# A change to a kernel

A Trainium2 kernel in raw Bass. Each change is traced through the code before it is run; then its result is given, and at the end why.

## The kernel

This version passes the check below.

~~~python
from contextlib import ExitStack
import numpy as np
import concourse.bass as bass
from concourse import mybir
F32 = mybir.dt.float32
F32R = mybir.dt.float32r
I32 = mybir.dt.int32
ALU = mybir.AluOpType
ACT = mybir.ActivationFunctionType
TABLES = 26
FEATURES = TABLES + 1
SLOTS = 32
COLUMNS = 14
PAIR_PARTS = 4
HOT = (0, 2, 3, 1, 7, 13, 16, 19, 21, 23, 25)
HOT_PARTS = (10, 10, 10, 8, 8, 8, 8, 8, 8, 8, 8)
STEPS = ((0, 8, 2), (0, 0, 8), (1, 8, 2), (1, 0, 8), (2, 8, 2), (2, 0, 8)) + tuple((n, 0, 8) for n in range(3, len(HOT)))
STEP_PARTS = 8
GATHERED = tuple(i for i in range(TABLES) if i not in HOT)
UNIT, BLOCK = 32, 64
TOGETHER = 4
GROUPS = len(GATHERED) // TOGETHER
SINGLE = len(GATHERED) % TOGETHER
UNITS_PER_TILE = 4
PASSES = 1 + UNITS_PER_TILE
GATHERS = PASSES * GROUPS
TURN_EARLY = {5 + p: p for p in range(9)}
EARLY = len(TURN_EARLY)
WARM = (4, 4, 4, 2)
FEATURE_OF = (0, *(1 + i for i in HOT), *(1 + i for i in GATHERED))
def pair_places():
    for k in range(4):
        for g in range(SLOTS):
            for i in range(PAIR_PARTS):
                c = 4 * i + k
                if g >= FEATURES or c >= COLUMNS:
                    yield 32 * k + g, i, None, False
                elif c + 1 <= g <= c + 13:
                    yield 32 * k + g, i, (c, g), False
                elif c + COLUMNS < FEATURES and g != c + COLUMNS:
                    yield 32 * k + g, i, (min(g, c + COLUMNS), max(g, c + COLUMNS)), True
                else:
                    yield 32 * k + g, i, None, False
FREE_ROWS = ((27, 5, 0, 4), (59, 5, 0, 4), (91, 5, 0, 3), (123, 3, 0, 3), (64, 64, 3, 1))
def dense_places():
    return [(p, i) for row, rows, part, parts in FREE_ROWS for p in range(row, row + rows) for i in range(part, part + parts)]
def pieces():
    whole = [(n * BLOCK, BLOCK) for n in range(7)]
    return whole + [(7 * BLOCK, UNIT), (7 * BLOCK + UNIT, UNIT)]
PIECES = pieces()
def pieces_through(sample):
    return sum(first + count <= sample for first, count in PIECES)
def pass_of(u):
    return PASSES * (u // UNITS_PER_TILE) + 1 + u % UNITS_PER_TILE
def dlrm_program(nc, ids, gathered_tables, hot_ids, hot_tables, dense_t, w_pairs, w_again, w2, columns, last_rows, late_rows, y):
    dim, batch = dense_t.shape
    P = 128
    tiles, units, blocks = batch // P, batch // UNIT, batch // BLOCK
    tile_blocks, quads = P // BLOCK, BLOCK // 4
    hidden1, hidden2 = w_pairs.shape[2], w2.shape[1]
    n1, n2 = hidden1 // P, hidden2 // P
    n_hot = len(HOT)
    table_ring, ids_ring, rows_ring = 5, 5, 9
    passes = tiles * PASSES
    n_steps = len(STEPS)
    hot_list = [(n, c) for n, (of, first, count) in enumerate(STEPS) for c in range(count)]
    act_share = [i for i, (n, c) in enumerate(hot_list) if c == 5]
    assert GROUPS == SINGLE == 3 and hidden1 == 512 and 1 + n_hot + len(GATHERED) == FEATURES
    with ExitStack() as ctx:
        def sbuf(name, shape, dt=F32):
            return ctx.enter_context(nc.sbuf_tensor(name, shape, dt))
        def psum(name, shape):
            return ctx.enter_context(nc.psum_tensor(name, shape, F32))
        def sem(name):
            return ctx.enter_context(nc.semaphore(name))
        ids_sb = sbuf("ids_sb", [P, tiles + 1, GATHERS], I32)
        row_at = sbuf("row_at", [P, tiles, GATHERS], I32)
        rows = sbuf("rows", [P, rows_ring, GROUPS, dim])
        dense_sb = sbuf("dense_sb", [P, batch])
        features_t = sbuf("features_t", [P, batch, SLOTS])
        pairs = sbuf("pairs", [P, 2, 2, PAIR_PARTS, P])
        late_sb = sbuf("late_sb", [P, PAIR_PARTS], I32)
        w_pairs_sb = sbuf("w_pairs_sb", [P, PAIR_PARTS, hidden1])
        w_again_sb = sbuf("w_again_sb", [P, PAIR_PARTS, hidden1])
        w2_sb = sbuf("w2_sb", [P, n1, hidden2])
        b1_sb = sbuf("b1_sb", [P, n1])
        last_rows_sb = sbuf("last_rows_sb", [P, 2, hidden2])
        hidden1_t = sbuf("hidden1_t", [P, n1, P])
        biased2 = sbuf("biased2", [P, hidden2])
        weighed2 = sbuf("weighed2", [P, 2, hidden2])
        ones = sbuf("ones", [1, P])
        y_columns = sbuf("y_columns", [P, tiles])
        y_rows = sbuf("y_rows", [tiles, P])
        ident = sbuf("ident", [P, P])
        row_ids = sbuf("row_ids", [P, 2, max(HOT_PARTS)])
        hot_ids_sb = sbuf("hot_ids_sb", [P, ids_ring, batch], I32)
        table_sb = sbuf("table_sb", [P, table_ring, STEP_PARTS * dim])
        table_hi = sbuf("table_hi", [P, 3, STEP_PARTS * dim], F32R)
        table_lo = sbuf("table_lo", [P, 3, STEP_PARTS * dim], F32R)
        distance = sbuf("distance", [P, 2, batch])
        one_hot = sbuf("one_hot", [P, 2, STEP_PARTS, batch], F32R)
        turn_ps = psum("turn_ps", [P, 2, 512])
        gram_ps = psum("gram_ps", [P, 2, quads, 2 * SLOTS])
        layer1_ps = psum("layer1_ps", [P, 512])
        layer2_ps = psum("layer2_ps", [P, 512])
        ids_in, dense_in, rows_found = sem("ids_in"), sem("dense_in"), sem("rows_found")
        hot_ids_in = [sem(f"hot_ids_in{n}") for n in range(n_hot)]
        hot_in = [sem(f"hot_in{n}") for n in range(n_steps)]
        weights_in, pair_weights_in = sem("weights_in"), sem("pair_weights_in")
        w_summed, start_zeroed = sem("w_summed"), sem("start_zeroed")
        ones_made = sem("ones_made")
        ident_zeroed, ident_made, row_ids_made = sem("ident_zeroed"), sem("ident_made"), sem("row_ids_made")
        hi_made, hi_banked, lo_made, distance_made = sem("hi_made"), sem("hi_banked"), sem("lo_made"), sem("distance_made")
        one_hot_dve, one_hot_act = sem("one_hot_dve"), sem("one_hot_act")
        step_used, hot_placed = sem("step_used"), sem("hot_placed")
        dense_joined = [sem(f"dense_joined{t}") for t in range(tiles)]
        rows_in = [sem(f"rows_in{p}") for p in range(passes)]
        first_ids_in = sem("first_ids_in")
        last_rows_in = sem("last_rows_in")
        turned, placed = sem("turned"), sem("placed")
        dense_placed = sem("dense_placed")
        gram_done, pairs_act, pairs_dve, folded = sem("gram_done"), sem("pairs_act"), sem("pairs_dve"), sem("folded")
        layer1_done, layer1_out = sem("layer1_done"), sem("layer1_out")
        layer2_done, layer2_biased = sem("layer2_done"), sem("layer2_biased")
        y_out, y_turned, y_copied, y_stored = sem("y_out"), sem("y_turned"), sem("y_copied"), sem("y_stored")
        n_pair_loads, n_other_loads = 2, 4
        first_gathered = 1 + n_hot
        flat_features = features_t[:, :, :].rearrange("p b s -> p (b s)")
        def samples_of(p):
            t, h = p // PASSES, p % PASSES - 1
            return (t * P, P) if h < 0 else (t * P + h * UNIT, UNIT)
        def pass_columns(p):
            first, size = samples_of(p)
            slots_of = slice(first_gathered, first_gathered + SINGLE) if size == P else slice(first_gathered + SINGLE, FEATURES)
            return features_t[:, first:first + size, slots_of]
        def turned_pass(p):
            first, size = samples_of(p)
            return turn_ps[:, p % 2, 0:P * GROUPS].rearrange("p (b s) -> p b s", b=size)
        last_turned = turn_ps[:, passes % 2, 0:UNIT * TOGETHER].rearrange("p (b s) -> p b s", s=TOGETHER)
        def pair_block(n, j, k):
            count = len(range(k, COLUMNS, 4))
            first, size = PIECES[n]
            b, nq = first % P + j, size // 4
            at = 2 * COLUMNS * (j % 2)
            src = gram_ps[32 * j:32 * j + FEATURES, n % 2, 0:nq, at:at + 2 * COLUMNS].rearrange("p q (h c) -> p q h c", h=2)
            src = src[:, :, :, k:k + 4 * (count - 1) + 1:4].rearrange("p q h i -> p h i q")
            return pairs[32 * k:32 * k + FEATURES, first // P % 2, :, 0:count, b:b + 4 * (nq - 1) + 1:4], src
        def quadrants_of_act(n):
            return (0,) if n == 7 else (0, 1)
        def hot_bank(n):
            return gram_ps[:, (n + n_hot) % 2, 0:quads // 2, :].rearrange("p q c -> p (q c)")
        banks = [layer1_ps[:, :], layer2_ps[:, :], gram_ps[:, 0, quads // 2:, :].rearrange("p q c -> p (q c)")]
        banked = [(n, c, min(count - c, 4)) for n, (of, first, count) in enumerate(STEPS) for c in range(0, count, 4)]
        def banked_before(n):
            return len([at for at in banked if at[0] < n])
        def columns_of(c, count):
            return slice(c * dim, (c + count) * dim)
        def row_id(n, c):
            of, first, count = STEPS[n]
            return row_ids[:, int(HOT_PARTS[of] != STEP_PARTS), first + c:first + c + 1]
        def last_of_table(n):
            return n + 1 == n_steps or STEPS[n + 1][0] != STEPS[n][0]
        def steps_through(table):
            return len([at for at in STEPS if at[0] <= table])
        def one_hot_at(i):
            n, c = hot_list[i]
            return one_hot[:, n % 2, c, :]
        def parts_made(n, of_act):
            return len([i for i, (m, c) in enumerate(hot_list) if m < n and (i in act_share) == of_act])
        layer1_at = [layer1_ps[:, m * P:(m + 1) * P] for m in range(n1)]
        layer2_at = [layer2_ps[:, h * hidden2:(h + 1) * hidden2] for h in range(2)]
        spare = gram_ps[:, 1, quads // 2:quads // 2 + 2, :].rearrange("p q c -> p (q c)")
        last_layer1_at = [layer1_ps[:, 0:P], turn_ps[:, 0, 0:P], turn_ps[:, 1, 0:P], spare]
        y_rows_at = layer1_ps[0:tiles, P:2 * P]
        def table_of(n):
            of, first, count = STEPS[n]
            at = (sum(HOT_PARTS[:of]) + first) * dim
            return hot_tables[:, at:at + count * dim]
        with nc.Block() as block:
            @block.sync
            def _(sp):
                sp.dma_start(ids_sb[:, 0:2, :], ids[:, 0:2, :]).then_inc(first_ids_in, 16)
                for n, (of, first, count) in enumerate(STEPS):
                    if n == 2:
                        sp.wait_ge(hot_in[0], 16)
                    if of != STEPS[n - 1][0] or n == 0:
                        if of >= ids_ring:
                            sp.wait_ge(one_hot_dve, parts_made(steps_through(of - ids_ring), False))
                            sp.wait_ge(one_hot_act, parts_made(steps_through(of - ids_ring), True))
                        sp.dma_start(hot_ids_sb[:, of % ids_ring, :], hot_ids[of:of + 1, :].broadcast_to([P, batch])).then_inc(hot_ids_in[of], 16)
                    if n >= table_ring:
                        sp.wait_ge(lo_made, banked_before(n - table_ring + 1))
                    if n >= 2:
                        sp.dma_start(table_sb[:, n % table_ring, 0:count * dim], table_of(n)).then_inc(hot_in[n], 16)
                    if n == 3:
                        sp.dma_start(ids_sb[:, 2:, :], ids[:, 2:, :]).then_inc(ids_in, 16)
                sp.dma_start(dense_sb[:, :], dense_t).then_inc(dense_in, 16)
                sp.dma_start(w_pairs_sb[:, :, :], w_pairs).then_inc(pair_weights_in, 16)
                sp.dma_start(w_again_sb[:, :, :], w_again).then_inc(pair_weights_in, 16)
                sp.dma_start(w2_sb[:, :, :], w2.rearrange("(c p) n -> p c n", p=P)).then_inc(weights_in, 16)
                sp.dma_start(last_rows_sb[:, :, :], last_rows.broadcast_to([P, 2, hidden2])).then_inc(weights_in, 16)
                sp.dma_start(b1_sb[:, :], columns).then_inc(weights_in, 16)
                sp.dma_start(late_sb[:, :], late_rows).then_inc(weights_in, 16)
                def join_dense(t):
                    at = 0
                    for row, rows, part, parts in FREE_ROWS:
                        sp.dma_start(pairs[row:row + rows, t % 2, 0, part:part + parts, :],
                                     dense_t[at:at + rows * parts, t * P:(t + 1) * P].rearrange("(r i) b -> r i b", i=parts)
                                     ).then_inc(dense_joined[t], 16)
                        at += rows * parts
                sp.wait_ge(start_zeroed, 4)
                join_dense(0)
                join_dense(1)
                for t in range(tiles - 2):
                    sp.wait_ge(layer1_done, (t + 1) * n1)
                    join_dense(t + 2)
                sp.wait_ge(y_copied, 1)
                sp.dma_start(y.rearrange("(t p) o -> t (p o)", p=P), y_rows[:, :]).then_inc(y_stored, 16)
                sp.wait_ge(y_stored, 16)
            @block.gpsimd
            def _(pool):
                nc.gpsimd.memset(ident[:, :], 0.0).then_inc(ident_zeroed, 1)
                for kind, parts in enumerate((STEP_PARTS, max(HOT_PARTS))):
                    nc.gpsimd.iota(row_ids[:, kind, 0:parts], pattern=[[1, parts]], base=0, channel_multiplier=parts,
                                   allow_small_or_imprecise_dtypes=True).then_inc(row_ids_made, 1)
                pool.wait_ge(ident_zeroed, 1)
                nc.gpsimd.affine_select(out=ident[:, :], in_=ident[:, :], compare_op=ALU.not_equal, fill=1.0,
                                        base=0, pattern=[[-1, P]], channel_multiplier=1).then_inc(ident_made, 1)
                for t in range(tiles):
                    pool.wait_ge(rows_found, 1 + min(t, 1))
                    for h in range(PASSES):
                        p = PASSES * t + h
                        if rows_ring <= p < rows_ring + EARLY:
                            pool.wait_ge(step_used, [n for n, early in TURN_EARLY.items() if early == p - rows_ring][0] + 1)
                        elif p >= rows_ring + EARLY:
                            pool.wait_ge(turned, p - rows_ring - EARLY + 1)
                        for m in range(GROUPS):
                            at = h * GROUPS + m
                            pool.indirect_dma_start(rows[:, p % rows_ring, m, :], None, gathered_tables,
                                                    bass.IndirectOffsetOnAxis(ap=row_at[:, t, at:at + 1], axis=0)
                                                    ).then_inc(last_rows_in if t == tiles - 1 and at == GATHERS - 1
                                                               else rows_in[p], 16)
            @block.scalar
            def _(act):
                act.dma_start(table_sb[:, 0, 0:STEPS[0][2] * dim], table_of(0)).then_inc(hot_in[0], 16)
                act.dma_start(table_sb[:, 1, :], table_of(1)).then_inc(hot_in[1], 16)
                def place_pass(p):
                    if p >= EARLY:
                        act.wait_ge(turned, p - EARLY + 1)
                    else:
                        act.wait_ge(step_used, [n for n, early in TURN_EARLY.items() if early == p][0] + 1)
                    act.copy(pass_columns(p), turned_pass(p)).then_inc(placed, 1)
                def place_last_pass():
                    p, most = passes - 1, TOGETHER * (GROUPS - 1)
                    act.wait_ge(turned, p - EARLY + 1)
                    act.copy(pass_columns(p)[:, :, 0:most], turned_pass(p)[:, :, 0:most]).then_inc(placed, 1)
                    act.wait_ge(turned, p - EARLY + 2)
                    act.copy(pass_columns(p)[:, :, most:], last_turned).then_inc(placed, 1)
                def act_part(n):
                    at = [hot_list[i][0] for i in act_share].index(n)
                    return at, act_share[at]
                def distance_part(n):
                    of = STEPS[n][0]
                    at, i = act_part(n)
                    act.wait_ge(hot_ids_in[of], 16)
                    if at >= 2:
                        act.wait_ge(one_hot_act, at - 1)
                    nc.scalar.activation(distance[:, at % 2, :], hot_ids_sb[:, of % ids_ring, :], ACT.Abs, scale=-1.0,
                                         bias=row_id(*hot_list[i])).then_inc(distance_made, 1)
                def one_hot_part(n):
                    at, i = act_part(n)
                    if n >= 2:
                        act.wait_ge(step_used, n - 1)
                    act.wait_ge(distance_made, at + 1)
                    nc.scalar.activation(one_hot_at(i), distance[:, at % 2, :], ACT.Relu, scale=-1.0,
                                         bias=1.0).then_inc(one_hot_act, 1)
                def high_part(n):
                    act.wait_ge(hot_in[n], 16)
                    if n >= 3:
                        act.wait_ge(step_used, n - 2)
                    own = columns_of(0, STEPS[n][2])
                    nc.scalar.activation(table_hi[:, n % 3, own], table_sb[:, n % table_ring, own], ACT.Copy).then_inc(hi_made, 1)
                def bank_high(n):
                    for at, (step, c, count) in enumerate(banked):
                        if step == n:
                            if at >= 3:
                                act.wait_ge(lo_made, at - 2)
                            act.wait_ge(hi_made, n + 1)
                            nc.scalar.activation(banks[at % 3][:, 0:count * dim], table_hi[:, n % 3, columns_of(c, count)].bitcast(F32),
                                                 ACT.Copy).then_inc(hi_banked, 1)
                def copy_whole(n):
                    of = STEPS[n][0]
                    act.wait_ge(step_used, n + 1)
                    for first, end in ((0, BLOCK), (BLOCK, batch)) if of == n_hot - 1 else ((0, batch),):
                        act.copy(features_t[:, first:end, 1 + of], hot_bank(of)[:, first:end]).then_inc(hot_placed, 1)
                high_part(0)
                bank_high(0)
                high_part(1)
                bank_high(1)
                act.wait_ge(row_ids_made, 2)
                distance_part(1)
                one_hot_part(1)
                high_part(2)
                bank_high(2)
                high_part(3)
                bank_high(3)
                for n in range(2, n_steps):
                    if STEPS[n][2] == STEP_PARTS:
                        one_hot_part(n)
                    if last_of_table(n - 1):
                        copy_whole(n - 1)
                    if n + 2 < n_steps:
                        high_part(n + 2)
                    if n + 1 < n_steps and STEPS[n + 1][2] == STEP_PARTS:
                        distance_part(n + 1)
                    if n + 2 < n_steps:
                        bank_high(n + 2)
                    if n - 1 in TURN_EARLY:
                        place_pass(TURN_EARLY[n - 1])
                copy_whole(n_steps - 1)
                place_pass(TURN_EARLY[n_steps - 1])
                place_pass(pass_of(7))
                def pairs_of_act(n, quadrants=(0, 1)):
                    act.wait_ge(gram_done, n + 1)
                    for j in quadrants:
                        for k in range(4):
                            last = act.copy(*pair_block(n, j, k))
                    if j == quadrants_of_act(n)[-1]:
                        last.then_inc(pairs_act, 1)
                def layer1_relu(t, at):
                    if t >= 1:
                        act.wait_ge(layer2_done, t)
                    for m in range(n1):
                        if t < tiles - 1:
                            act.wait_ge(layer1_done, (t + 1) * n1)
                        else:
                            act.wait_ge(layer1_done, t * n1 + m + 1)
                        nc.scalar.activation(hidden1_t[:, m, :], at[m], ACT.Relu, bias=b1_sb[:, m:m + 1]).then_inc(layer1_out, 1)
                act.wait_ge(weights_in, 16 * n_other_loads)
                pairs_of_act(0)
                pairs_of_act(1)
                place_pass(PASSES * 2)
                place_pass(pass_of(8))
                pairs_of_act(2)
                place_pass(pass_of(9))
                layer1_relu(0, layer1_at)
                pairs_of_act(3)
                place_pass(pass_of(10))
                pairs_of_act(4)
                place_pass(pass_of(11))
                layer1_relu(1, layer1_at)
                place_pass(PASSES * 3)
                pairs_of_act(5, (0,))
                place_pass(pass_of(12))
                place_pass(pass_of(13))
                pairs_of_act(5, (1,))
                pairs_of_act(6, (0,))
                place_pass(pass_of(14))
                pairs_of_act(6, (1,))
                pairs_of_act(7, (0,))
                place_last_pass()
                layer1_relu(2, layer1_at)
                pairs_of_act(8)
                layer1_relu(tiles - 1, last_layer1_at)
                act.wait_ge(y_turned, 1)
                act.copy(y_rows[:, :], y_rows_at).then_inc(y_copied, 1)
            @block.vector
            def _(dve):
                nc.vector.memset(features_t[:, 0:batch // 2, FEATURES:SLOTS], 0.0).then_inc(start_zeroed, 1)
                dve.wait_ge(first_ids_in, 16)
                nc.vector.tensor_tensor(row_at[:, 0, :], ids_sb[:, 1, :], ids_sb[:, 0, :], ALU.add).then_inc(rows_found, 1)
                nc.vector.memset(features_t[:, batch // 2:, FEATURES:SLOTS], 0.0).then_inc(start_zeroed, 1)
                dve.wait_ge(row_ids_made, 2)
                def find_other_rows():
                    dve.wait_ge(ids_in, 16)
                    starts = ids_sb[:, 0:1, :].broadcast_to([P, tiles - 1, GATHERS])
                    nc.vector.tensor_tensor(row_at[:, 1:, :], ids_sb[:, 2:, :], starts, ALU.add).then_inc(rows_found, 1)
                def low_pieces(n, pieces):
                    for at in [at for at, (step, c, count) in enumerate(banked) if step == n][pieces]:
                        step, c, count = banked[at]
                        own = columns_of(c, count)
                        dve.wait_ge(hi_banked, at + 1)
                        nc.vector.tensor_tensor(table_lo[:, n % 3, own], table_sb[:, n % table_ring, own],
                                                banks[at % 3][:, 0:count * dim], ALU.subtract).then_inc(lo_made, 1)
                first_piece, second_piece = slice(0, 1), slice(1, None)
                for i, (n, c) in enumerate(hot_list):
                    of = STEPS[n][0]
                    if c == 0:
                        dve.wait_ge(hot_ids_in[of], 16)
                        if n >= 2:
                            dve.wait_ge(step_used, n - 1)
                    if i not in act_share:
                        nc.vector.tensor_scalar(one_hot_at(i), hot_ids_sb[:, of % ids_ring, :], row_id(n, c),
                                                None, ALU.is_equal).then_inc(one_hot_dve, 1)
                    if n == 0 and c == 1:
                        low_pieces(0, first_piece)
                    if n == 1 and c == 2:
                        low_pieces(1, first_piece)
                    if n == 1 and c == 4:
                        low_pieces(1, second_piece)
                    if n == 3 and c == 0:
                        find_other_rows()
                    if n == n_steps - 1 and c in (1, 4):
                        nc.vector.memset(pairs[:, c // 4, :, :, :], 0.0).then_inc(start_zeroed, 1)
                    if n + 1 < n_steps and n > 0:
                        if c == (7 if n == 1 else min(2, STEPS[n][2] - 1)):
                            low_pieces(n + 1, first_piece)
                        if c == (7 if n == 1 else min(6, STEPS[n][2] - 1)):
                            low_pieces(n + 1, second_piece)
                dve.wait_ge(dense_in, 16)
                nc.vector.tensor_copy(features_t[:, :, 0], dense_sb[:, :]).then_inc(dense_placed, 1)
                dve.wait_ge(pair_weights_in, 16 * n_pair_loads)
                for n in range(PAIR_PARTS):
                    nc.vector.tensor_tensor(w_pairs_sb[:, n, :], w_pairs_sb[:, n, :], w_again_sb[:, n, :], ALU.add).then_inc(w_summed, 1)
                def pairs_of_dve(n):
                    dve.wait_ge(gram_done, n + 1)
                    for j in [j for j in range(4) if j not in quadrants_of_act(n)]:
                        for k in range(4):
                            last = nc.vector.tensor_copy(*pair_block(n, j, k))
                    last.then_inc(pairs_dve, 1)
                def fold(n):
                    dve.wait_ge(pairs_act, n + 1)
                    dve.wait_ge(pairs_dve, n + 1)
                    first, size = PIECES[n]
                    dve.wait_ge(dense_joined[first // P], 16 * len(FREE_ROWS))
                    b = first % P
                    both = pairs[:, first // P % 2, :, :, b:b + size]
                    late = late_sb[:, :].rearrange("p (i o) -> p i o", o=1).broadcast_to([P, PAIR_PARTS, size])
                    nc.vector.copy_predicated(both[:, 0], late, both[:, 1]).then_inc(folded, 1)
                def score(t):
                    dve.wait_ge(layer2_done, t + 1)
                    biased = layer2_at[t % 2]
                    if t < tiles - 1:
                        nc.vector.tensor_tensor(biased2[:, :], layer2_at[t % 2], last_rows_sb[:, 0, :], ALU.add).then_inc(layer2_biased, 1)
                        dve.wait_ge(layer2_biased, t + 1)
                        biased = biased2[:, :]
                    nc.vector.scalar_tensor_tensor(weighed2[:, t % 2, :], biased, 0.0, last_rows_sb[:, 1, :], ALU.max, ALU.mult,
                                                   accum_out=y_columns[:, t:t + 1]).then_inc(y_out, 1)
                nc.vector.memset(ones[:, :], 1.0).then_inc(ones_made, 1)
                dve.wait_ge(weights_in, 16 * n_other_loads)
                pairs_of_dve(0)
                pairs_of_dve(1)
                fold(0)
                fold(1)
                pairs_of_dve(2)
                fold(2)
                pairs_of_dve(3)
                fold(3)
                score(0)
                pairs_of_dve(4)
                fold(4)
                pairs_of_dve(5)
                fold(5)
                score(1)
                pairs_of_dve(6)
                pairs_of_dve(7)
                fold(6)
                fold(7)
                pairs_of_dve(8)
                fold(8)
                score(2)
                score(3)
            @block.tensor
            def _(pe):
                def turn_pass(p):
                    if p >= 2:
                        pe.wait_ge(placed, p - 1)
                    pe.wait_ge(rows_in[p], 16 * GROUPS)
                    wide = P // samples_of(p)[1]
                    for m in range(GROUPS):
                        out = turned_pass(p)[:, :, m * wide:(m + 1) * wide].rearrange("p b s -> p s b")
                        last = nc.tensor.transpose(out, rows[:, p % rows_ring, m, :], ident[:, :])
                    if p >= EARLY:
                        last.then_inc(turned, 1)
                def turn_last_pass():
                    p = passes - 1
                    pe.wait_ge(placed, p - 1)
                    pe.wait_ge(rows_in[p], 16 * (GROUPS - 1))
                    for m in range(GROUPS - 1):
                        out = turned_pass(p)[:, :, m * TOGETHER:(m + 1) * TOGETHER].rearrange("p b s -> p s b")
                        last = nc.tensor.transpose(out, rows[:, p % rows_ring, m, :], ident[:, :])
                    last.then_inc(turned, 1)
                    pe.wait_ge(placed, p)
                    pe.wait_ge(last_rows_in, 16)
                    nc.tensor.transpose(last_turned.rearrange("p b s -> p s b"), rows[:, p % rows_ring, GROUPS - 1, :], ident[:, :]).then_inc(turned, 1)
                def products(n):
                    first, size = PIECES[n]
                    if n < 2:
                        pe.wait_ge(dense_placed, 1)
                        pe.wait_ge(hot_placed, n_hot + n)
                    pe.wait_ge(placed, pass_of((first + size) // UNIT - 1) + 1 + (first + size == batch))
                    if n >= 2:
                        pe.wait_ge(pairs_act, n - 1)
                        pe.wait_ge(pairs_dve, n - 1)
                    for q in range(size // 4):
                        for h in range(2):
                            b = first + q * 4 + 2 * h
                            last = nc.tensor.matmul(gram_ps[64 * h:64 * h + SLOTS + FEATURES, n % 2, q, 0:4 * COLUMNS],
                                                    flat_features[:, b * SLOTS:b * SLOTS + SLOTS + FEATURES],
                                                    features_t[:, b:b + 2, 0:2 * COLUMNS], start=True, stop=True)
                    last.then_inc(gram_done, 1)
                def layer1_pairs(t, m, at):
                    pe.wait_ge(folded, pieces_through((t + 1) * P))
                    for i in range(PAIR_PARTS):
                        last = nc.tensor.matmul(at[m], w_pairs_sb[:, i, m * P:(m + 1) * P], pairs[:, t % 2, 0, i, :],
                                                start=(i == 0), stop=(i == PAIR_PARTS - 1))
                    last.then_inc(layer1_done, 1)
                def layer1(t, parts):
                    if t >= 1:
                        pe.wait_ge(layer1_out, t * n1)
                    for m in parts:
                        layer1_pairs(t, m, layer1_at)
                def layer2(t):
                    if t >= 1:
                        pe.wait_ge(layer2_biased, t)
                    for i in range(n1):
                        if t == tiles - 1:
                            pe.wait_ge(layer1_out, t * n1 + i + 1)
                        elif i == 0:
                            pe.wait_ge(layer1_out, (t + 1) * n1)
                        last = nc.tensor.matmul(layer2_at[t % 2], hidden1_t[:, i, :], w2_sb[:, i, :],
                                                start=(i == 0 and t < tiles - 1), stop=(i == n1 - 1))
                    last.then_inc(layer2_done, 1)
                def last_bias():
                    pe.wait_ge(layer2_biased, tiles - 1)
                    pe.wait_ge(weights_in, 16 * n_other_loads)
                    pe.wait_ge(ones_made, 1)
                    nc.tensor.matmul(layer2_at[(tiles - 1) % 2], ones[:, :], last_rows_sb[0:1, 0, :], start=True, stop=False)
                pe.wait_ge(ident_made, 1)
                for copies in WARM:
                    idents = ident[:, :].rearrange("p (o c) -> p o c", o=1).broadcast_to([P, copies, P])
                    nc.tensor.matmul(turn_ps[:, 1, 0:copies * P], ident[:, :], idents, start=True, stop=True)
                for i, (n, c) in enumerate(hot_list):
                    of, first, count = STEPS[n]
                    if c == STEP_PARTS - 2 and n in TURN_EARLY:
                        turn_pass(TURN_EARLY[n])
                    if c == 0 and of >= 2:
                        pe.wait_ge(hot_placed, of - 1)
                    if c == 0:
                        pe.wait_ge(hi_made, n + 1)
                    if c % 4 == 0:
                        pe.wait_ge(lo_made, banked.index((n, c, min(count - c, 4))) + 1)
                    if i in act_share:
                        pe.wait_ge(one_hot_act, act_share.index(i) + 1)
                    else:
                        pe.wait_ge(one_hot_dve, i + 1 - len([a for a in act_share if a < i]))
                    own = columns_of(c, 1)
                    begins, ends = n == 0 or of != STEPS[n - 1][0], last_of_table(n)
                    nc.tensor.matmul(hot_bank(of), table_hi[:, n % 3, own], one_hot_at(i),
                                     start=(begins and c == 0), stop=False)
                    last = nc.tensor.matmul(hot_bank(of), table_lo[:, n % 3, own], one_hot_at(i),
                                            start=False, stop=(ends and c == count - 1))
                    if c == count - 1:
                        last.then_inc(step_used, 1)
                turn_pass(pass_of(7))
                products(0)
                products(1)
                turn_pass(PASSES * 2)
                turn_pass(pass_of(8))
                products(2)
                turn_pass(pass_of(9))
                pe.wait_ge(w_summed, PAIR_PARTS)
                layer1(0, (0, 1, 2, 3))
                products(3)
                turn_pass(pass_of(10))
                layer2(0)
                products(4)
                layer1(1, (0, 1))
                turn_pass(pass_of(11))
                layer1(1, (2, 3))
                turn_pass(PASSES * 3)
                products(5)
                turn_pass(pass_of(12))
                layer2(1)
                turn_pass(pass_of(13))
                products(6)
                turn_pass(pass_of(14))
                layer1(2, (0,))
                products(7)
                layer1(2, (1, 2))
                turn_last_pass()
                layer1(2, (3,))
                products(8)
                layer2(2)
                for m in range(n1):
                    layer1_pairs(tiles - 1, m, last_layer1_at)
                last_bias()
                layer2(tiles - 1)
                pe.wait_ge(y_out, tiles)
                nc.tensor.transpose(y_rows_at, y_columns[:, :], ident[:, :]).then_inc(y_turned, 1)
def kernel(**inputs):
    import numpy as _np
    import concourse.bacc as _bacc
    from concourse import mybir as _mybir
    from concourse.bass_utils import run_bass_kernel_spmd as _run
    nc = _bacc.Bacc("TRN2", target_bir_lowering=False, num_devices=1)
    arrays = {}
    def give(name, a):
        a = _np.ascontiguousarray(a)
        arrays[f"in_{name}"] = a
        return nc.dram_tensor(f"in_{name}", a.shape, _mybir.dt.from_np(a.dtype), kind="ExternalInput").ap()
    w1 = _np.asarray(inputs["W_top1"])
    dim = inputs["r_dense_features"].shape[1]
    pair_row = {}
    for a in range(FEATURES):
        for b in range(a + 1, FEATURES):
            pair_row[a, b] = dim + len(pair_row)
    w_pairs = _np.zeros((128, PAIR_PARTS, w1.shape[1]), w1.dtype)
    late_rows = _np.zeros((128, PAIR_PARTS), _np.int32)
    for p, i, pair, late in pair_places():
        late_rows[p, i] = late
        if pair is not None:
            w_pairs[p, i] = w1[pair_row[tuple(sorted(FEATURE_OF[s] for s in pair))]]
    w_again = _np.zeros_like(w_pairs)
    for d, (p, i) in enumerate(dense_places()):
        w_pairs[p, i] = w1[d]
        w_again[p, i] = w1[dim + len(pair_row) + d]
    columns = _np.asarray(inputs["b_top1"]).reshape(-1, 128).T
    last_rows = _np.stack([_np.asarray(inputs[n]).reshape(-1) for n in ("b_top2", "W_top3")])[None]
    tables = [_np.asarray(inputs[f"tbl_{i}"]) for i in range(TABLES)]
    ids = _np.asarray(inputs["ids"])
    single = ids[:, list(GATHERED[:SINGLE])].reshape(-1, 128, SINGLE).transpose(1, 0, 2)
    by_unit = ids[:, list(GATHERED[SINGLE:])].reshape(-1, UNITS_PER_TILE, UNIT, GROUPS, TOGETHER)
    by_unit = by_unit.transpose(4, 2, 0, 1, 3).reshape(128, -1, UNITS_PER_TILE * GROUPS)
    starts = _np.cumsum([0] + [tables[i].shape[0] for i in GATHERED])[:-1].astype(_np.int32)
    single_starts = _np.tile(starts[None, :SINGLE], (128, 1))
    unit_starts = _np.tile(_np.repeat(starts[SINGLE:].reshape(GROUPS, TOGETHER).T, UNIT, axis=0), UNITS_PER_TILE)
    table_starts = _np.concatenate([single_starts, unit_starts], axis=1).astype(_np.int32)
    hot_tables = []
    for i, parts in zip(HOT, HOT_PARTS):
        padded = _np.zeros((128 * parts, dim), w1.dtype)
        padded[:tables[i].shape[0]] = tables[i]
        hot_tables.append(padded.reshape(128, parts * dim))
    args = [
        give("ids", _np.concatenate([table_starts[:, None], _np.concatenate([single, by_unit], axis=2)], axis=1)),
        give("gathered_tables", _np.concatenate([tables[i] for i in GATHERED])),
        give("hot_ids", ids.T[list(HOT)]),
        give("hot_tables", _np.concatenate(hot_tables, axis=1)),
        give("dense_t", _np.asarray(inputs["r_dense_features"]).T),
        give("w_pairs", w_pairs),
        give("w_again", w_again),
        give("w2", inputs["W_top2"]),
        give("columns", columns),
        give("last_rows", last_rows),
        give("late_rows", late_rows),
    ]
    y = nc.dram_tensor("y", (inputs["ids"].shape[0], 1), _mybir.dt.float32, kind="ExternalOutput").ap()
    dlrm_program(nc, *args, y)
    r = _run(nc, [arrays], core_ids=[0])
    return r.results[0]["y"]
~~~

## The check

Each version is built for the chip and then run in the instruction-level simulator with its race detector on. The run must end, and the outputs must be finite and agree with the reference within bounds. A version can fail by a data race, a semaphore race, a deadlock, NaN or inf, wrong values, a read of memory that it has not written, or a refusal by the build. The simulator fills memory that was never written with NaN and refuses most reads of bytes that still belong to an earlier tile.

## Change 1, to the kernel above

~~~diff
--- before.py
+++ after.py
@@ -12,9 +12,9 @@
 SLOTS = 32
 COLUMNS = 14
 PAIR_PARTS = 4
-HOT = (0, 2, 3, 1, 7, 13, 16, 19, 21, 23, 25)
-HOT_PARTS = (10, 10, 10, 8, 8, 8, 8, 8, 8, 8, 8)
-STEPS = ((0, 8, 2), (0, 0, 8), (1, 8, 2), (1, 0, 8), (2, 8, 2), (2, 0, 8)) + tuple((n, 0, 8) for n in range(3, len(HOT)))
+HOT = (0, 2, 3, 5, 1, 7, 13, 16, 19, 21, 23, 25)
+HOT_PARTS = (10, 10, 10, 10, 8, 8, 8, 8, 8, 8, 8, 8)
+STEPS = tuple(step for n, parts in enumerate(HOT_PARTS) for step in ((n, 8, 2), (n, 0, 8)) if parts == 10 or step[1] == 0)
 STEP_PARTS = 8
 GATHERED = tuple(i for i in range(TABLES) if i not in HOT)
 UNIT, BLOCK = 32, 64
@@ -23,8 +23,8 @@
 SINGLE = len(GATHERED) % TOGETHER
 UNITS_PER_TILE = 4
 PASSES = 1 + UNITS_PER_TILE
-GATHERS = PASSES * GROUPS
-TURN_EARLY = {5 + p: p for p in range(9)}
+GATHERS = SINGLE + UNITS_PER_TILE * GROUPS
+TURN_EARLY = {n: p for p, n in enumerate([n for n, step in enumerate(STEPS) if n >= 5 and step[2] == STEP_PARTS])}
 EARLY = len(TURN_EARLY)
 WARM = (4, 4, 4, 2)
 FEATURE_OF = (0, *(1 + i for i in HOT), *(1 + i for i in GATHERED))
@@ -65,7 +65,7 @@
     n_steps = len(STEPS)
     hot_list = [(n, c) for n, (of, first, count) in enumerate(STEPS) for c in range(count)]
     act_share = [i for i, (n, c) in enumerate(hot_list) if c == 5]
-    assert GROUPS == SINGLE == 3 and hidden1 == 512 and 1 + n_hot + len(GATHERED) == FEATURES
+    assert GROUPS == 3 and SINGLE > 0 and hidden1 == 512 and 1 + n_hot + len(GATHERED) == FEATURES
     with ExitStack() as ctx:
         def sbuf(name, shape, dt=F32):
             return ctx.enter_context(nc.sbuf_tensor(name, shape, dt))
@@ -133,9 +133,11 @@
             first, size = samples_of(p)
             slots_of = slice(first_gathered, first_gathered + SINGLE) if size == P else slice(first_gathered + SINGLE, FEATURES)
             return features_t[:, first:first + size, slots_of]
+        def gathers_of(p):
+            return SINGLE if samples_of(p)[1] == P else GROUPS
         def turned_pass(p):
             first, size = samples_of(p)
-            return turn_ps[:, p % 2, 0:P * GROUPS].rearrange("p (b s) -> p b s", b=size)
+            return turn_ps[:, p % 2, 0:P * gathers_of(p)].rearrange("p (b s) -> p b s", b=size)
         last_turned = turn_ps[:, passes % 2, 0:UNIT * TOGETHER].rearrange("p (b s) -> p b s", s=TOGETHER)
         def pair_block(n, j, k):
             count = len(range(k, COLUMNS, 4))
@@ -234,8 +236,8 @@
                             pool.wait_ge(step_used, [n for n, early in TURN_EARLY.items() if early == p - rows_ring][0] + 1)
                         elif p >= rows_ring + EARLY:
                             pool.wait_ge(turned, p - rows_ring - EARLY + 1)
-                        for m in range(GROUPS):
-                            at = h * GROUPS + m
+                        for m in range(gathers_of(p)):
+                            at = m if h == 0 else SINGLE + (h - 1) * GROUPS + m
                             pool.indirect_dma_start(rows[:, p % rows_ring, m, :], None, gathered_tables,
                                                     bass.IndirectOffsetOnAxis(ap=row_at[:, t, at:at + 1], axis=0)
                                                     ).then_inc(last_rows_in if t == tiles - 1 and at == GATHERS - 1
@@ -319,7 +321,6 @@
                         place_pass(TURN_EARLY[n - 1])
                 copy_whole(n_steps - 1)
                 place_pass(TURN_EARLY[n_steps - 1])
-                place_pass(pass_of(7))
                 def pairs_of_act(n, quadrants=(0, 1)):
                     act.wait_ge(gram_done, n + 1)
                     for j in quadrants:
@@ -465,9 +466,9 @@
                 def turn_pass(p):
                     if p >= 2:
                         pe.wait_ge(placed, p - 1)
-                    pe.wait_ge(rows_in[p], 16 * GROUPS)
+                    pe.wait_ge(rows_in[p], 16 * gathers_of(p))
                     wide = P // samples_of(p)[1]
-                    for m in range(GROUPS):
+                    for m in range(gathers_of(p)):
                         out = turned_pass(p)[:, :, m * wide:(m + 1) * wide].rearrange("p b s -> p s b")
                         last = nc.tensor.transpose(out, rows[:, p % rows_ring, m, :], ident[:, :])
                     if p >= EARLY:
@@ -552,7 +553,6 @@
                                             start=False, stop=(ends and c == count - 1))
                     if c == count - 1:
                         last.then_inc(step_used, 1)
-                turn_pass(pass_of(7))
                 products(0)
                 products(1)
                 turn_pass(PASSES * 2)
~~~

### Trace

1. The diff in order:
   - `HOT` gains table 5 at position 3. `HOT_PARTS` has four tens and eight eights. `STEPS` is generated.
   - `GATHERS` becomes `SINGLE + UNITS_PER_TILE * GROUPS`, and `TURN_EARLY` is computed.
   - The assert is loosened.
   - `gathers_of` is added and `turned_pass` is sized by it, which touches `turn_ps`.
   - The Pool gather loop changes its trip count and the index `at` (`rows`, `row_at`, `rows_in`, `last_rows_in`).
   - `place_pass(pass_of(7))` leaves the scalar stream (`placed`).
   - `turn_pass` uses `gathers_of` for its wait and loop.
   - `turn_pass(pass_of(7))` leaves the tensor stream (`turned`).

2. Constants.
   - `n_hot` is 12 and `GATHERED` has 14 members, so `GROUPS`=3 and `SINGLE`=2. 1+12+14=27=`FEATURES`, so the assert holds.
   - `STEPS` is (0,8,2),(0,0,8),(1,8,2),(1,0,8),(2,8,2),(2,0,8),(3,8,2),(3,0,8), then tables 4..11 as steps 8..15, 16 in all.
   - `TURN_EARLY` is 5:0, 7:1, 8:2, 9:3, 10:4, 11:5, 12:6, 13:7, 14:8, 15:9, with `EARLY`=10. `PIECES` covers 512 samples, so there are 4 tiles and 20 passes.

3. Do the host arrays match `GATHERS`=14? `single` has 2 columns and `by_unit` has 4*3=12. `single_starts` is 2 wide and `unit_starts` is 3*4=12 wide. `ids` is [128,5,14], equal to `ids_sb`. `table_of(6)` begins at part 40 and the sum runs over the same `HOT_PARTS` as the host concatenation. The size of table 5 is not printed; it must be at most 1280 rows for `padded`, and nothing shown contradicts that.

4. Gather indices. For h=0, `at` is 0,1. For h=1 it is 2,3,4, and for h=4 it is 11,12,13. At t=3, `at`=13 equals `GATHERS - 1` and increments `last_rows_in`, so `rows_in[19]` gets 32, matching `16 * (GROUPS - 1)`. `rows_in[15]` gets 32 and its wait is 16*2. Each unit pass gets 48 and waits for 48. A whole-tile pass leaves `rows[..., 2, :]` unwritten, but its loop reads only m=0,1.

5. Shapes. A whole pass takes `turn_ps[..., 0:256]` as b=128, s=2, and the destination is slots 13:15. A unit pass takes 0:384 as b=32, s=12, with destination 15:27. `wide` is 1 or 4, so transposes write [P,1,128] or [P,4,32]. In the last pass, `most`=8 and the tail is 4 slots, equal to `last_turned`. `FEATURE_OF` uses the same slot order.

6. Is pass 9 still turned and placed once, in order? `pass_of(7)` is 5+1+3=9. It now runs in step 15 at c=6, through `turn_pass(TURN_EARLY[n])`, and is placed by `place_pass(TURN_EARLY[n_steps - 1])`. That waits `step_used`>=16, whose increment rides on the last matmul of step 15, after the transposes. The Trainium skill's TensorE page says matmuls start and complete in program order, so this covers the transposes. The removed calls would have been duplicates.

7. `turned` counts. Passes 10..18 give 9, and the last pass gives 10 and then 11. `place_pass(10)` waits 1. `place_last_pass` waits 19-10+1=10 and then 11. They match. `placed` ends at 21, and `products(8)` waits `pass_of(15)`+1+1=21. `products(3)` waits 10, met by pass 9.

8. The `turn_ps` ring. `turn_pass(2)` in step 8 waits `placed`>=1. Pass 0 is placed at the end of scalar trip n=6, which needs only step 5 done. `turn_pass(3)` in step 9 waits 2; pass 1 is placed at the end of trip n=8, after step 7. `turn_pass(9)` waits 8; pass 7 is placed in trip n=14, after step 13. Trip n=7 finds 6 absent from `TURN_EARLY` and places nothing, so no pass is skipped or repeated. `turn_pass(10)` waits 9 and `turn_pass(11)` waits 10.

9. The `rows` ring of 9. p=9 waits for `step_used` 6 (pass 0, step 5). p=10 waits for 8 (pass 1, step 7). p=18 waits for 16 (pass 9, step 15), slot 0. p=19 takes the `turned` branch with 19-9-10+1=1, which is pass 10, slot 1, the right predecessor. Pass 9 is gathered after step 5 and needed in step 15, with no cycle.

10. Does the new two-column step 6 break the split-table pipeline?
    - `banked` for steps 5..8 is two, one, two, two pieces. Vector makes step 6's piece in step 5 at c=2; at c=6 the `slice(1, None)` is empty. In step 6, min(2,1)=1 and min(6,1)=1, so both pieces of step 7 come at c=1, in order. In step 7, c=2 and c=6 serve step 8.
    - Scalar `bank_high(7)` runs in trip 5; its second piece needs the lows through step 5's first piece, made during step 4. `bank_high(8)` in trip 6 has a second piece that needs step 7's first low, made at step 6 c=1, whose `hi_banked` came in trip 5. Vector's entry to step 6 waits `step_used` 5 only. No cycle appears.

11. Buffers of those steps. `table_lo` slot (n+1)%3 was last used by n-2, and Vector already waited `step_used` n-1. `high_part(n)` waits n-2, covering step n-3. `table_sb` slot n%5 waits the lows of step n-5. `hot_ids_sb` for table 5 (step 9) waits all one-hots of table 0, both engines; the scalar distance reads precede their `one_hot_act`. Distance slots count by `act_share`: step 7 is index 3, waits `one_hot_act`>=2, and slot 1 is free.

12. Does the parity of `hot_bank` shift onto the gram products? Table 11 gives (11+12)%2=1 and table 10 gives bank half 0. `hot_placed` is 11 through table 10, then 12 and 13. `products(0)` writes half 0 and waits 12, so table 10's copy is finished and the first 64 samples of table 11 are placed. `products(1)` writes half 1 and waits 13, after both reads. `banks[2]` lies in half 0, upper bank; its last reader is Vector's low piece, and the tensor engine waited on every `lo_made`.

13. Zeroing: `n == n_steps - 1` is step 15, with c 1 and 4, so `start_zeroed` reaches 4. `row_id` for table 3 selects the ten-part iota with columns 8,9 and then 0..7, the layout of the padded reshape. Semaphores grow by one id and two step semaphores, while the 256 in the skill is far off. SBUF tensors do not grow.

14. Weighing. No count, ring or shape is left mismatched. The riskiest new access is pass 9's transpose inside step 15 with its placement on `step_used`; the increment on that step's last matmul and `placed`>=8 close it. The remaining doubt is the unprinted size of table 5. The forecast is a pass.

Verdict before the run: it passes the check (chance of passing: 91 in 100).

### Result

The version passed the check. It also gave the right result on a Trainium2 chip.

## Why change 1 passed

A near version failed with a data race:

~~~text
RaceCondition: Single-core race (core 0)
WRITE(rows) without proper synchronization with prior op WRITE(rows) that updates rows_in1 to 16, but this WRITE only waited on rows_in1 >= 0. Both are SDMA packets (numbered per (queue, engine) ring, over the whole run, in the order their producers registered them): prior is packets on SWDGE queue 0 (qPoolDynamic) engines 0,1,2,3,4,5,6,7,8,9,10,11,12,13,14,15 (#2 on engine 0); current is packets on SWDGE queue 0 (qPoolDynamic) engines 0,1,2,3,4,5,6,7,8,9,10,11,12,13,14,15 (#28 on engine 0): same ring (engine 0), but no packet from #2 up to (not including) #28 carries DMB or WB, and a bit on t [cut]
[cut]
~~~

From that version to this one:

~~~diff
--- before.py
+++ after.py
@@ -25,5 +25,5 @@
 PASSES = 1 + UNITS_PER_TILE
 GATHERS = SINGLE + UNITS_PER_TILE * GROUPS
-TURN_EARLY = {5 + p: p for p in range(11)}
+TURN_EARLY = {n: p for p, n in enumerate([n for n, step in enumerate(STEPS) if n >= 5 and step[2] == STEP_PARTS])}
 EARLY = len(TURN_EARLY)
 WARM = (4, 4, 4, 2)
@@ -341,4 +341,5 @@
                 pairs_of_act(0)
                 pairs_of_act(1)
+                place_pass(PASSES * 2)
                 place_pass(pass_of(8))
                 pairs_of_act(2)
@@ -555,4 +556,5 @@
                 products(0)
                 products(1)
+                turn_pass(PASSES * 2)
                 turn_pass(pass_of(8))
                 products(2)
~~~

It holds because `TURN_EARLY` takes only steps with `step[2] == STEP_PARTS`. Table 3 is now split, so step 6 is `(3, 8, 2)`, with c only 0 and 1. Inside the step loop, the tensor engine turns a pass only at `c == STEP_PARTS - 2`, which is 6, so step 6 can turn none. The filter sends pass 1 to step 7.

The near version had `{5 + p: p for p in range(11)}`, which put pass 1 on step 6. `turn_pass(1)` was never issued there, and with it went the only wait on `rows_in[1]`. Pool still took step 6 as the release: for p=10 it waited `step_used`>=7 and wrote `rows` slot 10%9=1.

The message fits: the prior write updates `rows_in1`, and nothing waited on it. Counting SWDGE packets on engine 0 from 0, pass 0 takes #0 and #1, so #2 is pass 1's first gather. Passes 0 to 9 make 2+12+2+12=28 gathers, so #28 is pass 10's first.

The deciding rule comes from the code and the message: a step's count frees a slot only if that step or an earlier one turned the pass. The Trainium skill's DMA page adds that two DMAs on one queue are not ordered without a wait on the first one's semaphore. A chip run of the near version: not run.

The trace in hindsight. The forecast was right. Steps 8 and 9 decided it: no pass is tied to step 6, and p=10 waits for step 7, which turns pass 1.

Step 3 is false: "`table_of(6)` begins at part 40". Step 6 is (3,8,2), so the start is 30+8=38.

Step 10 is false: "its second piece needs the lows through step 5's first piece". That piece is at=11 and waits `lo_made`>=9, which includes step 5's second piece; both are made in step 4, so the conclusion stands.

Step 3 left the unprinted size of table 5 open; the passing run settles that it fits `padded`.

To carry over. When a table of steps gains one of a different length, check that every step used as a key for other work actually reaches the loop index that issues that work, and that a ring slot's release count comes from a step that really read the slot, or a later one.
